# A change to a kernel

A Trainium2 kernel in raw Bass. Each change is traced through the code before it is run; then its result is given, and at the end why.

## The inputs

From the reference program:

~~~python
kernel_name = 'mk_xattn_ffn_d2_seqx_r8_9e25c6'
~~~

The reference program's inputs, by name, type and shape:

~~~text
x: float32 [4, 256, 128]
ctx_768: float32 [4, 256, 96]
L0_xattn_Wq: float32 [128, 128]
L0_xattn_bq: float32 [128]
L0_xattn_Wk: float32 [96, 128]
L0_xattn_bk: float32 [128]
L0_xattn_Wv: float32 [96, 128]
L0_xattn_bv: float32 [128]
L0_ffn_gate_w: float32 [64, 128]
L0_ffn_gate_b: float32 [64]
L0_ffn_w1: float32 [64, 88, 128]
L0_ffn_w2: float32 [64, 128, 88]
L0_ffn_w3: float32 [64, 88, 128]
L0_ffn_ws1: float32 [176, 128]
L0_ffn_ws2: float32 [128, 176]
L0_ffn_ws3: float32 [176, 128]
L1_xattn_Wq: float32 [128, 128]
L1_xattn_bq: float32 [128]
L1_xattn_Wk: float32 [128, 96]
L1_xattn_bk: float32 [128]
L1_xattn_Wv: float32 [128, 96]
L1_xattn_bv: float32 [128]
L1_xattn_Wo: float32 [128, 128]
L1_xattn_bo: float32 [128]
L1_ffn_Wr: float32 [128, 8]
L1_ffn_W1: float32 [8, 128, 512]
L1_ffn_b1: float32 [8, 512]
L1_ffn_W2: float32 [8, 512, 128]
L1_ffn_b2: float32 [8, 128]
~~~

## The kernel

This version passes the check below. Parts that the changes do not touch are left out, as marked.

~~~python
from contextlib import ExitStack
import concourse.bass as bass
from concourse import mybir
F32 = mybir.dt.float32
F32R = mybir.dt.float32r
BF16 = mybir.dt.bfloat16
F16 = mybir.dt.float16
I32 = mybir.dt.int32
U32 = mybir.dt.uint32
ALU = mybir.AluOpType
ACT = mybir.ActivationFunctionType
X = mybir.AxisListType.X
P = 128
T = 1024
NC = T // P
NB = 4
TB = T // NB
KV = 256
CD = 96
EPS = 1e-5
E0, K0, CAP0, I0 = 64, 6, 64, 88
SI = 2 * I0
GE = 8
NG = E0 // GE
GS = GE * CAP0
NPAIR = GS // P
NH, HD = 16, 8
PARTS_Q = (0, 1, 2, 0, 1, 2, 0, 1)
PARTS_K = (0, 0, 0, 1, 1, 1, 2, 2)
NCOMB = len(PARTS_Q)
KROWS = NCOMB * HD
VW = HD + 1
RING0 = 3
WCOLS = GE * (SI + P)
NPROB = 8
LAG = 17
TAIL_AT = {"transposes": 22, "division": 22, "normed transposes": 24, "normed copy": 24,
           "output": 26, "residual": 26}
TAIL_STEP = 6
TAIL_LAST = {6: dict(zip(TAIL_AT, (65, 65, 66, 66, 67, 67))),
             7: dict(zip(TAIL_AT, (66, 66, 67, 67, 68, 68)))}
NORMED_BANK = [7] * 7 + [4]
STATISTICS, NORMALISE, NORM_T, NORMED, OPERANDS = (48, 68), (49, 70), (54, 70), (54, 70), (54, 71)
ROUTER_LOGITS, ROUTER_SUB, ROUTER_EXP, ROUTER_CHOICES = (56, 72), (56, 72), (57, 73), (58, 73)
ROUTER_RANKS, ROUTER_WEIGHTS, ROUTER_T, ROUTER_WT = (60, 74), (60, 75), (63, 76), (63, 76)
ROUTER_BANK, ROUTER_BANK_T, SUM_BANK = (1, 7), (0, 7), (7, 1, 2)
LAST_CHUNKS = ((0, 4), (4, 2), (6, 2))
TILE0 = NB * NH
QS = [(0, 0), (1, 0), (0, 1), (1, 1)] + [(e, h2) for e in range(2, 8) for h2 in range(2)]
def rows_at(q):
    return min(4 * q + 5, 62)
SCALE1 = 1.0 / float(HD) ** 0.5
SLOTS = LAG + 64 + 64 + 2
# ... lines 54 to 56 left out
NF = F1 // P
A_WQ0, A_WQ1, A_WO1, A_GATE, A_WS1, A_WS3, A_WR, A_END = 0, 128, 256, 384, 448, 624, 800, 808
B_BQ0, B_BQ1, B_B1, B_B2, B_END = 0, 1, 2, 34, 42
def view(ap, *dims):
    return bass.AP(ap.tensor, ap.offset, [list(ap.ap[0])] + [list(d) for d in dims])
def build(nc, x_in, ctx_in, packa_in, packc_in, bias_in, gateb_in, bo_in, ws2_in, w13_in, w2_in,
          ew1_in, ew2_in, out):
    with ExitStack() as ctx:
        def sb(name, shape, dt=F32):
            return ctx.enter_context(nc.sbuf_tensor(name, shape, dt))
        def sem(name):
            return ctx.enter_context(nc.semaphore(name))
        def sems(name, n):
            return [sem(f"{name}{i}") for i in range(n)]
        bank = [ctx.enter_context(nc.psum_tensor(f"bank{i}", [P, 512], F32)) for i in range(8)]
        ident = sb("ident", [P, P])
# ... lines 73 to 114 left out
        equal, before = (ra[:, :].bitcast(BF16).rearrange("p (h a c e) -> p a h c e", h=2, a=2,
                                                          c=4)[:, i] for i in range(2))
        rk = sb("rk", [P, NG, NC, GE, 2], BF16)
        NW = 5
        sparts = sb("sparts", [P, NC, E0, NW], BF16)
        sres = sb("sres", [P, NC, E0])
        hs = [qbuf[0:I0, :], kbuf[0:I0, :]]
        SH_BANKS = [(6, 5), (0, 1), (6, 5), (0, 1)]
        GATE_BANK = [4, 7]
        def w13(e):
            at = (e // GE) % RING0 * WCOLS + (e % GE) * SI
            return big[:, at:at + SI]
        def w2(e):
            at = (e // GE) % RING0 * WCOLS + GE * SI + (e % GE) * P
            return big[0:I0, at:at + P]
        xb = ctxT[:, :].rearrange("p (a s) -> p a s", a=2)
        PTs = splits
# ... lines 132 to 154 left out
        NA = 3
# ... lines 156 to 170 left out
        xn_dram = nc.dram_tensor("normalised", [T, P], F32, kind="Internal").ap()
        kscratch = nc.dram_tensor("k_parts", [3, P, T], BF16, kind="Internal").ap()
        qscratch = nc.dram_tensor("q_parts", [NB, 3, P, TB], BF16, kind="Internal").ap()
        ld_x, ld_ctx, ld_packa, ld_packc, ld_small = (
            sem("ld_x"), sem("ld_ctx"), sem("ld_packa"), sem("ld_packc"), sem("ld_small"))
        ld_w0, ld_w1 = sems("ld_w0_", NG), sems("ld_w1_", E1)
        c_row, c_all = sem("c_row"), sem("c_all")
        dve_step, pool_step = sem("dve_step"), sem("pool_step")
        ln_var, ln_rstd, ln_out, ln_tps, ln_tsb = (
            sem("ln_var"), sem("ln_rstd"), sem("ln_out"), sem("ln_tps"), sem("ln_tsb"))
        k0_ps, k0_sb, v0_ps, v0_sb = sem("k0_ps"), sem("k0_sb"), sem("v0_ps"), sem("v0_sb")
        k1_ps, k1_hi, k1_res, k1_mid, k1_lo = (
# ... lines 183 to 191 left out
        e_P, e_W, e_id, e_xb, e_xgT, e_T, e_PTa, e_PTv = (
            sem("e_P"), sem("e_W"), sem("e_id"), sem("e_xb"), sem("e_xgT"), sem("e_T"), sem("e_PTa"), sem("e_PTv"))
        xn_out, e_xg = sem("xn_out"), sems("e_xg", NG)
        e_H, e_sil, e_gv, e_gTp, e_gT = (
            sem("e_H"), sem("e_sil"), sem("e_gv"), sem("e_gTp"), sem("e_gT"))
        e_Y, e_yh, e_yl, e_comb = sem("e_Y"), sem("e_yh"), sem("e_yl"), sem("e_comb")
        z_sb, z_T, x2_sb = sem("z_sb"), sem("z_T"), sem("x2_sb")
        q1_ps, q1_f, q1_hi, q1_res, q1_mid, q1_lo = (
            sem("q1_ps"), sem("q1_f"), sem("q1_hi"), sem("q1_res"), sem("q1_mid"), sem("q1_lo"))
        qd_out, qs_in, nm_in = sems("qd_out", NB), sems("qs_in", NB), sems("nm_in", 2 * NB)
        a_zero, a_S, a_max, a_nmp, a_nmTp, a_nmT, a_ST, a_exp = (
            sem("a_zero"), sem("a_S"), sem("a_max"), sem("a_nmp"), sem("a_nmTp"), sem("a_nmT"),
            sem("a_ST"), sem("a_exp"))
        a_O, a_oun, a_oT, a_on, a_onTp, a_onT, a_out, x3_sb = (
            sem("a_O"), sem("a_oun"), sem("a_oT"), sem("a_on"), sem("a_onTp"), sem("a_onT"),
            sem("a_out"), sem("x3_sb"))
        r_x, r_ps, r_sub, r_exp, r_oh, r_rank, r_wp, r_wTp, r_wT = (
            sem("r_x"), sem("r_ps"), sem("r_sub"), sem("r_exp"), sem("r_oh"), sem("r_rank"),
            sem("r_wp"), sem("r_wTp"), sem("r_wT"))
        f_w1, f_w2, f_H, f_act, f_hi, f_lo, f_Y, f_bc, f_wbc, f_yw, f_acc = (
            sem("f_w1"), sem("f_w2"), sem("f_H"), sem("f_act"), sem("f_hi"), sem("f_lo"), sem("f_Y"),
            sem("f_bc"), sem("f_wbc"), sem("f_yw"), sem("f_acc"))
        f_oT, x4_sb, st_out = sem("f_oT"), sem("x4_sb"), sem("st_out")
        def half(h2):
            return slice(h2 * 512, h2 * 512 + 512)
        def chunk(c):
            return slice(c * P, (c + 1) * P)
        def batch(b):
            return slice(b * TB, (b + 1) * TB)
        LN_CHUNKS = ([range(0, 4), range(4, 8)] * 2 + [range(2 * b, 2 * b + 2) for b in range(NB)]
                     + [range(0, 4), range(4, 8)])
        LN_BANK = [0, 1, 2, 3, 4, 5, 4, 5, 0, 7]
        Z_BANK = [2, 3, 0, 1]
        def ln_before(step):
            return max([s + 1 for s in range(step) if set(LN_CHUNKS[s]) & set(LN_CHUNKS[step])],
                       default=0)
        NT = 2 * E1 * NF
        def query_rest(b):
            return (ra, rb)[b // 2][:, b % 2 * TB:(b % 2 + 1) * TB]
        def shared_silu(i):
            return xb[0:I0, i % 2, :]
        def tail_chunk(step, e):
            for c in range(NC):
                if TAIL_LAST[c][step] == e if c in TAIL_LAST else (
                        NH * (c // 2) + TAIL_AT[step] + TAIL_STEP * (c % 2) == e):
                    return c
            return None
        VALUES1_AT = (3, 5)
        block = ctx.enter_context(nc.Block())
        @block.sync
        def _(sp):
            def group_weights(g):
                at = g % RING0 * WCOLS
                es = slice(g * GE, (g + 1) * GE)
                sp.dma_start(big[:, at:at + GE * SI].rearrange("p (e i) -> p e i", e=GE),
                             w13_in[:, es, :]).then_inc(ld_w0[g], 16)
                sp.dma_start(big[0:I0, at + GE * SI:at + WCOLS].rearrange("p (e d) -> p e d", e=GE),
                             w2_in[:, es, :]).then_inc(ld_w0[g], 16)
            def expert_weights(e):
                sp.dma_start(ew[:, e % RING1, 0, :], ew1_in[:, e, :]).then_inc(ld_w1[e], 16)
                sp.dma_start(ew[:, e % RING1, 1, :].rearrange("p (f d) -> p f d", f=NF),
                             ew2_in[:, e, :, :]).then_inc(ld_w1[e], 16)
            sp.dma_start(ctxT[0:CD, :], ctx_in).then_inc(ld_ctx, 16)
            sp.dma_start(packc[:, :, :], packc_in).then_inc(ld_packc, 16)
            sp.dma_start(x[:, :, :], x_in.rearrange("(c p) d -> p c d", p=P)).then_inc(ld_x, 16)
            sp.dma_start(packa[:, :], packa_in).then_inc(ld_packa, 16)
            sp.dma_start(biases[:, :], bias_in).then_inc(ld_small, 16)
# ... lines 259 to 271 left out
            for h2 in range(2):
                sp.wait_ge(ln_out, 3 + h2)
                sp.dma_start(xn_dram.rearrange("(c p) d -> p c d", p=P)[:, 4 * h2:4 * h2 + 4, :],
                             xn[:, 4 * h2:4 * h2 + 4, :]).then_inc(xn_out, 16)
            for g in range(RING0, NG):
                sp.wait_ge(e_Y, g - RING0 + 1)
                group_weights(g)
            sp.wait_ge(e_T, NPAIR * (NG - NG % 3))
            for e in range(RING1):
                expert_weights(e)
            def queries_stacked(b):
                sp.wait_ge(q1_hi, b + 1)
                sp.wait_ge(q1_mid, b + 1)
                sp.dma_start(qscratch[b, 0:2].rearrange("j p t -> p j t"),
                             parts[:, 0:2, batch(b)]).then_inc(qd_out[b], 16)
                sp.wait_ge(q1_lo, b + 1)
                sp.dma_start(qscratch[b, 2], parts[:, 2, batch(b)]).then_inc(qd_out[b], 16)
                sp.wait_ge(qd_out[b], 32)
                rows = qscratch[b].rearrange("j (d h) t -> (j d) h t", d=HD)
                for i in range(0, NCOMB, 3):
                    n = min(3, NCOMB - i)
                    sp.dma_start(qs[i * HD:(i + n) * HD, b, :, :], rows[0:n * HD]
                                 ).then_inc(qs_in[b], 16)
            def maxima_stacked(k):
                b, hs8 = k // 2, slice(k % 2 * 8, k % 2 * 8 + 8)
                sp.wait_ge(a_nmT, k + 1)
                for part in range(3):
                    sp.dma_start(qs[KROWS + part:KROWS + part + 1, b, hs8, :],
                                 nmT[k % 2][part * 8:(part + 1) * 8, batch(b)]
                                 ).then_inc(nm_in[k], 16)
            queries_stacked(0)
            queries_stacked(1)
            sp.wait_ge(c_all, 1 + NB)
            for k in range(2 * NB):
                maxima_stacked(k)
                if k < 2:
                    queries_stacked(2 + k)
            for e in range(RING1, E1):
                sp.wait_ge(f_w2, e - RING1 + 1)
                expert_weights(e)
            for i, (c, n) in enumerate(LAST_CHUNKS):
                sp.wait_ge(x4_sb, i + 1)
                sp.dma_start(out.rearrange("(c p) d -> p c d", p=P)[:, c:c + n, :],
                             x[:, c:c + n, :]).then_inc(st_out, 16)
            sp.wait_ge(st_out, 16 * len(LAST_CHUNKS))
        @block.gpsimd
        def _(pool):
            steps = [0]
            def chained(ins):
                steps[0] += 1
                ins.then_inc(pool_step, 1)
                pool.wait_ge(pool_step, steps[0])
            pool.memset(ctxT[CD:CD + 1, :], 1.0).then_inc(c_row, 1)
            pool.wait_ge(c_row, 1)
            pool.memset(mhalf[:, :], -0.5)
            pool.memset(zero[:, :], 0.0)
            pool.memset(ident[:, :], 0.0)
            pool.memset(identb[:, :], 0.0)
            chained(pool.memset(ones[:, :], 1.0))
            chained(pool.memset(selw[:, :, :], 0.0))
            pool.affine_select(out=ident[:, :], in_=ident[:, :], compare_op=ALU.not_equal, fill=1.0,
                               base=0, pattern=[[-1, P]], channel_multiplier=1)
            pool.affine_select(out=identb[:, :], in_=identb[:, :], compare_op=ALU.not_equal,
                               fill=1.0, base=0, pattern=[[-1, P]], channel_multiplier=1)
# ... lines 336 to 338 left out
            chained(pool.tensor_copy(iota_e[:, :], iota_i[:, :]))
            pool.tensor_scalar(iota_s[:, :], iota_e[:, :], 1.0, None, ALU.add).then_inc(c_all, 1)
            def power(step):
                n = len(LN_CHUNKS[step])
                cs = slice(LN_CHUNKS[step][0], LN_CHUNKS[step][0] + n)
                pool.wait_ge(ln_var, step + 1)
                if ln_before(step):
                    pool.wait_ge(ln_out, ln_before(step))
                pool.tensor_tensor(out=rstd[:, cs], in0=veps[:, cs], in1=mhalf[:, 0:n],
                                   op=ALU.pow).then_inc(ln_rstd, 1)
            power(0)
            power(1)
            pool.wait_ge(ln_rstd, 2)
            pool.iota(token_i[:, :, 0], pattern=[[P, NC]], base=0, channel_multiplier=0)
            chained(pool.iota(token_i[:, :, 1], pattern=[[0, NC]], base=0, channel_multiplier=1))
# ... lines 354 to 363 left out
            chained(pool.memset(ks[KROWS:P, :, :].bitcast(F32), 0.0))
            power(2)
            power(3)
            pool.wait_ge(ln_rstd, 4)
            for h2 in range(2):
                cs = slice(4 * h2, 4 * h2 + 4)
                pool.wait_ge(g_score, h2 + 1)
                chained(pool.tensor_copy(sparts[:, cs, :, 0], score[:, cs, :]))
                chained(pool.tensor_tensor(out=sres[:, cs, :], in0=score[:, cs, :],
                                           in1=sparts[:, cs, :, 0], op=ALU.subtract))
                chained(pool.tensor_copy(sparts[:, cs, :, 1], sres[:, cs, :]))
                pool.tensor_tensor(out=sparts[:, cs, :, 2], in0=sres[:, cs, :],
                                   in1=sparts[:, cs, :, 1], op=ALU.subtract).then_inc(g_parts, 1)
            pool.wait_ge(g_parts, 2)
            for i in range(4):
                part = hs[i // 2][:, half(i % 2)]
                pool.wait_ge(sh_sil, i + 1)
                pool.tensor_tensor(out=part, in0=part, in1=shared_silu(i),
                                   op=ALU.mult).then_inc(sh_sb, 1)
            pool.wait_ge(sh_sb, 4)
            pool.wait_ge(xn_out, 32)
            for g in range(NG):
                pool.wait_ge(e_id, g + 1)
                if g >= 2:
                    pool.wait_ge(e_xgT, g - 1)
                for j in range(NPAIR):
                    pool.indirect_dma_start(
                        out=xg[:, g % 2, j, :], out_offset=None, in_=xn_dram,
                        in_offset=bass.IndirectOffsetOnAxis(
                            ap=slot_token[:, g % 3, j:j + 1], axis=0)).then_inc(e_xg[g], 16)
            ones_pair = 0x3F803F80
            chained(pool.memset(ks[KROWS:KROWS + 3, :, :].bitcast(I32), ones_pair))
            def query_zeros(b):
                n = NH * TB // 2
                pool.memset(big[KROWS:P, b * n:(b + 1) * n], 0.0).then_inc(c_all, 1)
            pool.wait_ge(e_Y, NG - 2)
            query_zeros(3)
            pool.wait_ge(e_Y, NG)
            for b in range(3):
                query_zeros(b)
            pool.wait_ge(c_all, 1 + NB)
            for step in range(4, 8):
                power(step)
            pool.wait_ge(ln_out, 8)
            pool.wait_ge(ld_small, 64)
            pool.tensor_tensor(out=x[:, :, :], in0=x[:, :, :], in1=view(bo[:, :], (0, NC), (1, P)),
                               op=ALU.add).then_inc(x2_sb, 1)
            def maxima_parts(k):
                cs, h8 = slice(2 * (k // 2), 2 * (k // 2) + 2), slice(k % 2 * 8, k % 2 * 8 + 8)
                pool.wait_ge(a_max, 8 * (k + 1))
                chained(pool.tensor_copy(nmp[:, cs, k % 2, 0, :], nm1[:, cs, h8]))
                chained(pool.tensor_tensor(out=nmr[:, cs, h8], in0=nm1[:, cs, h8],
                                           in1=nmp[:, cs, k % 2, 0, :], op=ALU.subtract))
                chained(pool.tensor_copy(nmp[:, cs, k % 2, 1, :], nmr[:, cs, h8]))
                pool.tensor_tensor(out=nmp[:, cs, k % 2, 2, :], in0=nmr[:, cs, h8],
                                   in1=nmp[:, cs, k % 2, 1, :],
                                   op=ALU.subtract).then_inc(a_nmp, 1)
            def split_weights(e, i):
                high, low, done, split = ((w1h, w1l, f_H, f_w1), (w2h, w2l, f_Y, f_w2))[i]
                pool.wait_ge(ld_w1[e], 32)
                if e >= 2:
                    pool.wait_ge(done, NF * (1 + max(QS.index((e - 2, h2)) for h2 in range(2))))
                chained(pool.tensor_copy(high[:, e % 2, :], ew[:, e % RING1, i, :]))
                pool.tensor_tensor(out=low[:, e % 2, :], in0=ew[:, e % RING1, i, :],
                                   in1=high[:, e % 2, :].bitcast(F32),
                                   op=ALU.subtract).then_inc(split, 1)
            pool.wait_ge(e_comb, NG - 1 + NB)
            for k in range(2 * NB):
                maxima_parts(k)
                if k < 4:
                    split_weights(k // 2, k % 2)
            power(8)
            power(9)
            for e in range(2, E1):
                for i in range(2):
                    split_weights(e, i)
        @block.scalar
        def _(a):
# ... lines 442 to 448 left out
            def first_keys1(h2):
                a.wait_ge(k1_ps, h2 + 1)
                a.copy(parts[:, 0, half(h2)], bank[h2][:, :]).then_inc(k1_hi, 1)
            def values1(h2):
                a.wait_ge(v1_ps, h2 + 1)
                for c in range(4):
                    ins = a.copy(vaug[:, 4 * h2 + c, :, 0:HD],
                                 bank[2 + h2][:, chunk(c)].rearrange("p (h d) -> p h d", h=NH))
                ins.then_inc(v1_sb, 1)
            def norm_transposed(step):
                a.wait_ge(ln_tps, step + 1)
                at, n = LN_CHUNKS[step][0] * P, len(LN_CHUNKS[step]) * P
                a.copy(xnT[:, at:at + n], bank[LN_BANK[step]][:, 0:n]).then_inc(ln_tsb, 1)
            norm_transposed(0)
            norm_transposed(1)
            def exp0(c):
                a.wait_ge(m0_sb, c + 1)
                a.activation(prob0[:, c, :], bank[4 + c % 2][:, 0:KV], ACT.Exp,
                             bias=nm0[:, c:c + 1], accum_out=sum0[:, c:c + 1]).then_inc(p0_sb, 1)
# ... lines 468 to 479 left out
            def shared_activation(i):
                a.wait_ge(sh_ps, i + 1)
                if i >= 2:
                    a.wait_ge(sh_sb, i - 1)
                a.activation(shared_silu(i), bank[SH_BANKS[i][0]][0:I0, :], ACT.Silu)
                a.copy(hs[i // 2][:, half(i % 2)], bank[SH_BANKS[i][1]][0:I0, :]
                       ).then_inc(sh_sil, 1)
            a.wait_ge(c_all, 1)
            a.copy(vaug[:, :, :, HD:HD + 1],
                   ones[:, :].rearrange("p (c h o) -> p c h o", c=NC, h=NH)).then_inc(v1_sb, 1)
# ... lines 490 to 498 left out
            def gathered(g):
                a.wait_ge(e_xgT, g + 1)
                if g >= 2:
                    a.wait_ge(e_H, 2 * (g - 1))
                a.copy(xb[:, g % 2, :], bank[7][:, :]).then_inc(e_xb, 1)
            def dispatch_odd(g, j):
                a.wait_ge(e_T, NPAIR * g + j + 1)
                if g >= 1:
                    a.wait_ge(e_comb, g)
                a.copy(PTs[:, j, :], bank[4][:, :].bitcast(BF16)).then_inc(e_PTa, 1)
            dispatch_odd(0, 1)
            gathered(0)
            for g in range(NG):
                for p2 in range(2):
                    a.wait_ge(e_H, 2 * g + p2 + 1)
                    if g >= 1:
                        a.wait_ge(e_gv, g)
                    a.activation(sil[:, 2 * p2:2 * p2 + 2, :],
                                 bank[5 + p2][:, 0:2 * SI].rearrange(
                                     "p (j i) -> p j i", j=2)[:, :, 0:I0],
                                 ACT.Silu).then_inc(e_sil, 1)
                if g + 1 < NG:
                    gathered(g + 1)
                if g >= 1:
# ... lines 523 to 526 left out
                dispatch_odd(g, 3)
                a.wait_ge(e_Y, g + 1)
                a.copy(yh, bank[7][:, :].rearrange("p (j d) -> p j d", j=NPAIR)).then_inc(e_yh, 1)
            for b in range(NB):
                a.wait_ge(e_comb, NG + b)
                a.copy(xnT[:, batch(b)], bank[b % 2][:, b // 2 * TB:(b // 2 + 1) * TB]
                       ).then_inc(z_sb, 1)
            def query_parts(b):
                a.wait_ge(q1_f, b + 1)
                a.copy(parts[:, 0, batch(b)], qf[:, batch(b)]).then_inc(q1_hi, 1)
                a.wait_ge(q1_res, b + 1)
                a.copy(parts[:, 1, batch(b)], query_rest(b)).then_inc(q1_mid, 1)
# ... lines 539 to 607 left out
        def _(pe):
            def mm(out_, lhsT, rhs, start=True, stop=True):
                return pe.matmul(out_, lhsT, rhs, start=start, stop=stop, skip_group_check=True)
            pe.wait_ge(ld_ctx, 16)
            pe.wait_ge(ld_packc, 16)
            pe.wait_ge(c_row, 1)
            ctxr = ctxT[0:CD + 1, :]
            def context_keys(first, w, done):
                for h2 in range(2):
                    mm(bank[first + h2][:, :], packc[:, w, :], ctxr[:, half(h2)]).then_inc(done, 1)
            def context_values(first, w, done, chunks=range(NC)):
                for c in chunks:
                    ins = mm(bank[first + c // 4][:, chunk(c % 4)], ctxr[:, chunk(c)],
                             packc[:, w, :])
                    if c % 4 == 3:
                        ins.then_inc(done, 1)
            context_keys(0, 0, k0_ps)
            context_values(2, 1, v0_ps)
            def norm_transposes(step):
                pe.wait_ge(ln_out, step + 1)
                if step in (2, 3):
                    pe.wait_ge(v1_sb, step - 1)
                if step == 8:
                    pe.wait_ge(a_max, NB * NH)
                for i, c in enumerate(LN_CHUNKS[step]):
                    ins = pe.transpose(bank[LN_BANK[step]][:, chunk(i)], xn[:, c, :], ident[:, :])
                ins.then_inc(ln_tps, 1)
            pe.wait_ge(c_all, 1)
            pe.wait_ge(k0_sb, 2)
            norm_transposes(0)
# ... lines 638 to 644 left out
            def scores0(c):
                if c % 4 == 0:
                    pe.wait_ge(q0_sb, c // 4 + 1)
                if c >= 2:
                    pe.wait_ge(p0_sb, c - 1)
                mm(bank[4 + c % 2][:, 0:KV], q0T[:, chunk(c)], k0T[:, batch(c // 2)]
                   ).then_inc(s0_ps, 1)
            def values0(c):
                pe.wait_ge(t0_sb, c + 1)
                if c >= 2:
                    pe.wait_ge(x1_sb, c - 1)
                else:
                    pe.wait_ge(k1_res, c + 1)
                b = c // 2
                mm(bank[c % 2][:, 0:P], probT0[:, c, 0:P], v0[:, 2 * b, :], stop=False)
                mm(bank[c % 2][:, 0:P], probT0[:, c, P:KV], v0[:, 2 * b + 1, :],
                   start=False).then_inc(o0_ps, 1)
# ... lines 662 to 680 left out
            def gate_logits(h2):
                pe.wait_ge(ln_tsb, 2 + h2 + 1)
                for c in range(4 * h2, 4 * h2 + 4):
                    ins = mm(bank[GATE_BANK[h2]][:, c * E0:(c + 1) * E0], xnT[:, chunk(c)],
                             packa[:, A_GATE:A_GATE + E0])
                ins.then_inc(g_ps, 1)
            def gate_ranks(h2):
                pe.wait_ge(g_sel, h2 + 1)
                for c in range(4 * h2, 4 * h2 + 4):
                    o = bank[GATE_BANK[h2]][:, c * E0:(c + 1) * E0]
                    for cc in range(c):
                        mm(o, ones[:, :], selb[:, cc, :], start=(cc == 0), stop=False)
                    ins = mm(o, tri[:, :], selb[:, c, :], start=(c == 0))
                ins.then_inc(g_rank, 1)
            def shared_hidden(i):
                ih, h2 = i // 2, i % 2
                b1, b3 = SH_BANKS[i]
                if i == 0:
                    pe.wait_ge(p0_sb, NC)
                    pe.wait_ge(t0_sb, NC)
                mm(bank[b1][0:I0, :], packa[:, A_WS1 + ih * I0:A_WS1 + (ih + 1) * I0],
                   xnT[:, half(h2)])
                mm(bank[b3][0:I0, :], packa[:, A_WS3 + ih * I0:A_WS3 + (ih + 1) * I0],
                   xnT[:, half(h2)]).then_inc(sh_ps, 1)
            def two_batches(tokens, i):
                return view(tokens[:, batch(i)], (2 * TB, 2), (1, TB))
            def shared_outputs(i):
                for ih in range(2):
                    mm(bank[i][:, :], ws2[:, ih, :], two_batches(hs[ih], i),
                       start=(ih == 0), stop=False)
# ... lines 711 to 722 left out
            def onehot(g, c, j):
                return onehots[g % 3][:, c * GS + j * P:c * GS + (j + 1) * P]
            def gathered_transposes(g):
                pe.wait_ge(e_xg[g], 16 * NPAIR)
                if g >= 2:
                    pe.wait_ge(e_yl, g - 1)
                for j in range(NPAIR):
                    ins = pe.transpose(bank[7][:, chunk(j)], xg[:, g % 2, j, :], ident[:, :])
                ins.then_inc(e_xgT, 1)
            def combine(g, b=None):
                pe.wait_ge(e_PTa, 2 * (g + 1))
                pe.wait_ge(e_PTv, 2 * (g + 1))
                for i in range(2) if b is None else [b % 2]:
                    for y, ready in ((yh, e_yh), (yl, e_yl)):
                        pe.wait_ge(ready, g + 1)
                        for j in range(NPAIR):
                            if b is None:
                                out_, slots = bank[i][:, :], two_batches(PTs[:, j, :], i)
                            else:
                                out_ = bank[i][:, b // 2 * TB:(b // 2 + 1) * TB]
                                slots = PTs[:, j, batch(b)]
                            ins = mm(out_, y[:, j, :], slots, start=False,
                                     stop=(g == NG - 1 and j == NPAIR - 1 and y is yl))
                ins.then_inc(e_comb, 1)
            def slot_numbers(g):
                pe.wait_ge(e_P, NC * (g + 1))
                if g >= 1:
                    pe.wait_ge(e_id, g)
                for j in range(NPAIR):
                    for c in range(NC):
                        ins = mm(bank[2][:, 2 * NW * j:2 * NW * (j + 1)], onehot(g, c, j),
                                 sparts[:, c, g * GE + 2 * j:g * GE + 2 * j + 2, :].rearrange(
                                     "p e k -> p (e k)"), start=(c == 0), stop=(c == NC - 1))
                ins.then_inc(e_W, 1)
            def hidden(g):
                pe.wait_ge(e_xb, g + 1)
                pe.wait_ge(ld_w0[g], 32)
                if g >= 1:
                    pe.wait_ge(e_gv, g)
                for j in range(NPAIR):
                    for s in range(2):
                        ins = mm(bank[5 + j // 2][64 * s:64 * s + 64, (j % 2) * SI:(j % 2 + 1) * SI],
                                 xb[:, g % 2, j * P + 64 * s:j * P + 64 * s + 64],
                                 w13(g * GE + 2 * j + s))
                    if j % 2:
                        ins.then_inc(e_H, 1)
            def dispatch_transposes(g, j):
                if 2 * g + j // 2:
                    pe.wait_ge((e_PTv, e_PTa)[j % 2], 2 * g + j // 2)
                for c in range(NC):
                    ins = pe.transpose(bank[3 + j % 2][:, :].bitcast(BF16)[:, chunk(c)],
                                       onehot(g, c, j), identb[:, :])
                ins.then_inc(e_T, 1)
            def hidden_transposes(g):
                pe.wait_ge(e_gv, g + 1)
                if g + 1 < NG:
                    pe.wait_ge(e_xb, g + 2)
                else:
                    pe.wait_ge(e_yl, g)
                for j in range(NPAIR):
                    ins = pe.transpose(bank[7][0:I0, chunk(j)], gv[:, j, :], ident[:, :])
                ins.then_inc(e_gTp, 1)
            def outputs(g):
                pe.wait_ge(e_gT, g + 1)
                for j in range(NPAIR):
                    for s in range(2):
                        ins = mm(bank[7][64 * s:64 * s + 64, chunk(j)],
                                 gT[:, j, 64 * s:64 * s + 64], w2(g * GE + 2 * j + s))
                ins.then_inc(e_Y, 1)
            pe.wait_ge(g_parts, 2)
            slot_numbers(0)
# ... lines 794 to 800 left out
            gathered_transposes(0)
            for g in range(NG):
                hidden(g)
                if g >= 1:
                    dispatch_transposes(g, 0)
                    combine(g - 1)
                if g + 1 < NG:
                    gathered_transposes(g + 1)
                if g >= 1:
                    dispatch_transposes(g, 1)
                if g + 2 < NG:
                    slot_numbers(g + 2)
                hidden_transposes(g)
# ... lines 814 to 816 left out
            def sum_transposes0(b):
                pe.wait_ge(z_sb, b + 1)
                for i in range(2):
                    ins = pe.transpose(bank[Z_BANK[b]][:, chunk(i)], xnT[:, chunk(2 * b + i)],
                                       ident[:, :])
                ins.then_inc(z_T, 1)
            for b in range(NB):
                if b >= 2:
                    pe.wait_ge(z_sb, b - 1)
                combine(NG - 1, b)
                if b >= 1:
                    sum_transposes0(b - 1)
            sum_transposes0(NB - 1)
            def queries1(b):
                pe.wait_ge(ln_tsb, 4 + b + 1)
                if b >= 2:
                    pe.wait_ge(q1_f, b - 1)
                mm(bank[6 + b % 2][:, 0:TB], packa[:, A_WQ1:A_WQ1 + P], xnT[:, batch(b)]
                   ).then_inc(q1_ps, 1)
            norm_transposes(4)
            norm_transposes(5)
            queries1(0)
            queries1(1)
            for b in (2, 3):
                norm_transposes(4 + b)
                queries1(b)
            transposed = {"maxima": 0, "outputs": 0}
            def max_scores(m):
                b, hp, i = m // NH, m % NH // 2, m % 2
                if m >= 2:
                    pe.wait_ge(a_max, m - 1)
                if m % NH == 0:
                    pe.wait_ge(qs_in[b], 48)
                for j in range(2):
                    h = 2 * hp + j
                    ins = mm(bank[m % 2][:, j * KV:(j + 1) * KV], qs[:, b, h, chunk(i)],
                             ks[:, h, batch(b)])
                ins.then_inc(a_S, 1)
            def maxima_transposes(k):
                pe.wait_ge(a_nmp, k + 1)
                if transposed["outputs"]:
                    pe.wait_ge(a_on, transposed["outputs"])
                transposed["maxima"] += 1
                for i in range(2):
                    ins = pe.transpose(bank[4][0:24, :].bitcast(BF16)[:, chunk(i)],
                                       nmp[:, 2 * (k // 2) + i, k % 2, :, :].rearrange(
                                           "p j h -> p (j h)"),
                                       identb[:, :])
                ins.then_inc(a_nmTp, 1)
            def exp_scores(e):
                b, h = e // NH, e % NH
                if h % 8 == 0:
                    pe.wait_ge(nm_in[e // 8], 48)
                if e >= 2:
                    pe.wait_ge(a_exp, e - 1)
                for kc in range(2):
                    ins = mm(bank[2 + e % 2][:, kc * TB:(kc + 1) * TB],
                             ks[:, h, chunk(2 * b + kc)], qs[:, b, h, :])
                ins.then_inc(a_ST, 1)
            def head_values(hg, kc):
                b, g4 = hg // 4, hg % 4
                if hg == 0:
# ... lines 879 to 881 left out
                    pe.wait_ge(a_oun, hg // 2 - 1)
                for i in range(4):
                    h = 4 * g4 + i
                    ins = mm(bank[5 + g4 // 2][32 * i:32 * i + VW,
                                               (g4 % 2) * TB:(g4 % 2 + 1) * TB],
                             vaug[:, 2 * b + kc, h, :],
                             prob1[:, (4 * hg + i) % NPROB, kc * TB:(kc + 1) * TB],
                             start=(kc == 0), stop=(kc == 1))
                if kc == 1:
                    ins.then_inc(a_O, 1)
            def output_transposes(c):
                b, i = c // 2, c % 2
                pe.wait_ge(a_oun, 2 * b + 2)
                pe.wait_ge(a_nmT, transposed["maxima"])
                if c >= 1:
                    pe.wait_ge(a_on, c)
                transposed["outputs"] += 1
                for g4 in range(4):
                    at = g4 * TB + i * P
                    ins = pe.transpose(bank[4][:, chunk(g4)], oun[:, at:at + P], ident[:, :])
                ins.then_inc(a_oT, 1)
            def normed_transposes(c):
                pe.wait_ge(a_on, c + 1)
                if 1 <= c < NC - 1:
                    pe.wait_ge(x3_sb, c)
                pe.transpose(bank[NORMED_BANK[c]][:, 0:P], onrm[:, c, :], ident[:, :]).then_inc(a_onTp, 1)
            def attention_out(c):
                pe.wait_ge(a_onT, c + 1)
                mm(bank[NORMED_BANK[c]][:, 0:P], onT[:, chunk(c)], packa[:, A_WO1:A_WO1 + P]).then_inc(a_out, 1)
            pe.wait_ge(c_all, 1 + NB)
            pe.wait_ge(v1_sb, 3)
            pe.wait_ge(ks_in, 16 * NCOMB)
            def router_logits(h2):
                pe.wait_ge(ln_tsb, 8 + h2 + 1)
                if h2 == 0:
                    pe.wait_ge(a_max, NB * NH)
                for c in range(4 * h2, 4 * h2 + 4):
                    ins = mm(bank[ROUTER_BANK[h2]][:, c * E1:(c + 1) * E1], xnT[:, chunk(c)],
                             packa[:, A_WR:A_WR + E1])
                ins.then_inc(r_ps, 1)
            def router_ranks(h2):
                pe.wait_ge(r_oh, h2 + 1)
                for c in range(4 * h2, 4 * h2 + 4):
                    o = bank[ROUTER_BANK[h2]][:, c * 2 * E1:(c + 1) * 2 * E1]
                    for cc in range(c):
                        mm(o, ones[:, :], roh[:, cc, :, :].rearrange("p k e -> p (k e)"),
                           start=(cc == 0), stop=False)
                    ins = mm(o, tri[:, :], roh[:, c, :, :].rearrange("p k e -> p (k e)"),
                             start=(c == 0))
                ins.then_inc(r_rank, 1)
            def router_transposes(h2):
                pe.wait_ge(r_wp, h2 + 1)
                for c in range(4 * h2, 4 * h2 + 4):
                    ins = pe.transpose(
                        bank[ROUTER_BANK_T[h2]][0:3 * E1, :].bitcast(BF16)[:, chunk(c)],
                        wparts[:, c, :, :].rearrange("p k e -> p (k e)"), identb[:, :])
                ins.then_inc(r_wTp, 1)
            def ffn_hidden(n):
                q, f = n // NF, n % NF
# ... lines 941 to 973 left out
            def weight_rows(q):
                e, h2 = QS[q]
                pe.wait_ge(r_wT, h2 + 1)
                if q < 2:
                    pe.wait_ge(a_oun, 2 * NB)
                else:
                    pe.wait_ge(f_wbc, q - 1)
                mm(bank[5 + q % 2][:, :], selw[:, e, :], wT[:, half(h2)]).then_inc(f_bc, 1)
            def sum_transposes(i):
                first, n = LAST_CHUNKS[i]
                pe.wait_ge(f_acc, 2 * (E1 - 1) - 1 + i)
                if i == 0:
                    pe.wait_ge(r_wT, 2)
                for c in range(n):
                    ins = pe.transpose(bank[SUM_BANK[i]][:, chunk(c)],
                                       accT[:, chunk(first + c)], ident[:, :])
                ins.then_inc(f_oT, 1)
            tail_steps = {"transposes": output_transposes, "normed transposes": normed_transposes,
                          "output": attention_out}
            for s in range(SLOTS):
# ... lines 994 to 1007 left out
                for h2 in range(2):
                    for at, step in ((NORM_T, norm_transposes), (ROUTER_LOGITS, router_logits),
                                     (ROUTER_RANKS, router_ranks),
                                     (ROUTER_T, router_transposes)):
                        if e == at[h2]:
                            step(8 + h2 if step is norm_transposes else h2)
                for hg in range(4 * NB):
                    for kc in range(2):
# ... lines 1016 to 1025 left out
        def _(v):
            steps = [0]
            def chained(ins):
                steps[0] += 1
                ins.then_inc(dve_step, 1)
                v.wait_ge(dve_step, steps[0])
            def statistics(step):
                cs = LN_CHUNKS[step]
                for c in cs:
                    ins = v.bn_stats(st[:, c, :], x[:, c, :])
                chained(ins)
                for c in cs:
                    ins = v.bn_aggr(mv[:, c, :], st[:, c, :])
                chained(ins)
                v.tensor_scalar(veps[:, cs[0]:cs[-1] + 1], mv[:, cs[0]:cs[-1] + 1, 1], EPS, None,
                                ALU.add).then_inc(ln_var, 1)
            def normalise(step):
                v.wait_ge(ln_rstd, step + 1)
                if ln_before(step):
                    v.wait_ge(ln_tps, ln_before(step))
                for c in LN_CHUNKS[step]:
                    ins = v.tensor_scalar(xn[:, c, :], x[:, c, :], mv[:, c, 0:1], rstd[:, c:c + 1],
                                          ALU.subtract, ALU.mult)
                ins.then_inc(ln_out, 1)
# ... lines 1050 to 1054 left out
            def keys1_residual(h2):
                v.wait_ge(k1_hi, h2 + 1)
                v.tensor_tensor(out=(ra, rb)[h2][:, :], in0=bank[h2][:, :],
                                in1=parts[:, 0, half(h2)], op=ALU.subtract).then_inc(k1_res, 1)
            def keys1_last(h2):
                v.wait_ge(k1_mid, h2 + 1)
                v.tensor_tensor(out=parts[:, 2, half(h2)], in0=(ra, rb)[h2][:, :],
                                in1=parts[:, 1, half(h2)], op=ALU.subtract).then_inc(k1_lo, 1)
# ... lines 1063 to 1067 left out
            def maximum0(c):
                v.wait_ge(s0_ps, c + 1)
                v.tensor_reduce(nm0[:, c:c + 1], bank[4 + c % 2][:, 0:KV], X, ALU.max,
                                negate=True).then_inc(m0_sb, 1)
            def residual1(c):
                v.wait_ge(p0_sb, c + 1)
                chained(v.reciprocal(rs0[:, c:c + 1], sum0[:, c:c + 1]))
                v.wait_ge(o0_ps, c + 1)
                v.scalar_tensor_tensor(out=x[:, c, :], in0=bank[c % 2][:, 0:P],
                                       scalar=rs0[:, c:c + 1], in1=x[:, c, :], op0=ALU.mult,
                                       op1=ALU.add).then_inc(x1_sb, 1)
# ... lines 1079 to 1095 left out
            def gate_less_maximum(h2):
                cs = slice(4 * h2, 4 * h2 + 4)
                logits = bank[GATE_BANK[h2]][:, h2 * 256:(h2 + 1) * 256].rearrange(
                    "p (c e) -> p c e", c=4)
                v.wait_ge(g_ps, h2 + 1)
                chained(v.tensor_reduce(nmg[:, cs], logits, X, ALU.max, negate=True))
                v.tensor_tensor(out=gate_tmp(ra, h2), in0=logits,
                                in1=view(nmg[:, cs], (1, 4), (0, E0)), op=ALU.add
                                ).then_inc(g_sub, 1)
            def gate_tmp(t, h2):
                return t[:, h2 * 256:(h2 + 1) * 256].rearrange("p (c e) -> p c e", c=4)
            def gate_choices(h2):
                cs, first = slice(4 * h2, 4 * h2 + 4), 4 * h2
# ... lines 1109 to 1136 left out
            def gate_slots(h2):
                v.wait_ge(g_rank, h2 + 1)
                for c in range(4 * h2, 4 * h2 + 4):
                    ins = v.tensor_tensor(
                        out=view(rk[:, 0, c, 0, 0:1], (NC * GE * 2, NG), (2, GE), (1, 2)),
                        in0=view(bank[GATE_BANK[h2]][:, c * E0:c * E0 + 1],
                                 (GE, NG), (1, GE), (0, 2)),
                        in1=view(selb[:, c, 0:1], (GE, NG), (1, GE), (0, 2)), op=ALU.mult)
                chained(ins)
            v.wait_ge(x1_sb, NC)
# ... lines 1147 to 1153 left out
            def dispatch(g, chunks=range(NC)):
                if g >= 3:
                    v.wait_ge(e_T, NPAIR * (g - 2))
                n, c = len(chunks), chunks[0]
                v.tensor_tensor(out=view(onehots[g % 3][:, c * GS:c * GS + 1], (CAP0, n * GE),
                                         (2, CAP0 // 2), (1, 2)),
                                in0=view(rk[:, g, c, 0, 0:1], (2, n * GE), (0, CAP0 // 2), (1, 2)),
                                in1=view(iota_s[:, 0:1], (0, n * GE), (2, CAP0 // 2), (1, 2)),
                                op=ALU.is_equal).then_inc(e_P, n)
            dispatch(0, range(0, 4))
            gate_slots(1)
            def slot_values(g):
                v.wait_ge(e_W, g + 1)
                for s in range(2):
                    ps = slice(64 * s, 64 * s + 64)
                    v.reduce_sum(wslot[ps, g % 3, :],
                                 view(bank[2][ps, NW * s:NW * s + 1], (2 * NW, NPAIR), (1, 3)), X)
                    ins = v.reduce_sum(
                        token_f[ps, :],
                        view(bank[2][ps, NW * s + 3:NW * s + 4], (2 * NW, NPAIR), (1, 2)), X)
                chained(ins)
                v.tensor_copy(slot_token[:, g % 3, :], token_f[:, :]).then_inc(e_id, 1)
            def dispatch_even(g, j):
                v.wait_ge(e_T, NPAIR * g + j + 1)
                if g >= 1:
                    v.wait_ge(e_comb, g)
                v.tensor_copy(PTs[:, j, :], bank[3][:, :].bitcast(BF16)).then_inc(e_PTv, 1)
# ... lines 1181 to 1186 left out
            dispatch(2)
            for g in range(NG):
                v.wait_ge(e_id, g + 1)
                v.wait_ge(e_sil, 2 * g + 2)
# ... lines 1191 to 1198 left out
                if g >= 1:
                    dispatch_even(g, 0)
                if g + 2 < NG:
                    slot_values(g + 2)
                dispatch_even(g, 2)
                v.wait_ge(e_yh, g + 1)
                v.tensor_tensor(out=yl, in0=bank[7][:, :].rearrange("p (j d) -> p j d", j=NPAIR),
                                in1=yh.bitcast(F32), op=ALU.subtract).then_inc(e_yl, 1)
                if g + 3 < NG:
                    dispatch(g + 3)
            def residual2(b):
                v.wait_ge(z_T, b + 1)
                xb2 = x[:, 2 * b:2 * b + 2, :]
                v.tensor_tensor(out=xb2, in0=xb2,
                                in1=bank[Z_BANK[b]][:, 0:TB].rearrange(
                                    "p (c d) -> p c d", c=2), op=ALU.add).then_inc(x2_sb, 1)
            def statistics2(b):
                v.wait_ge(x2_sb, b + 1)
                statistics(4 + b)
            def queries(b):
                v.wait_ge(q1_ps, b + 1)
                v.tensor_scalar(qf[:, batch(b)], bank[6 + b % 2][:, 0:TB],
                                biases[:, B_BQ1:B_BQ1 + 1], SCALE1, ALU.add,
                                ALU.mult).then_inc(q1_f, 1)
            def query_residual(b):
                v.wait_ge(q1_hi, b + 1)
                v.tensor_tensor(out=query_rest(b), in0=qf[:, batch(b)], in1=parts[:, 0, batch(b)],
                                op=ALU.subtract).then_inc(q1_res, 1)
            def query_last(b):
                v.wait_ge(q1_mid, b + 1)
                v.tensor_tensor(out=parts[:, 2, batch(b)], in0=query_rest(b),
                                in1=parts[:, 1, batch(b)], op=ALU.subtract).then_inc(q1_lo, 1)
# ... lines 1231 to 1248 left out
            def operands(h2):
                v.wait_ge(ln_tsb, 8 + h2 + 1)
                chained(v.tensor_copy(xTh[:, half(h2)], xnT[:, half(h2)]))
                v.tensor_tensor(out=xTl[:, half(h2)], in0=xnT[:, half(h2)],
                                in1=xTh[:, half(h2)].bitcast(F32), op=ALU.subtract
                                ).then_inc(r_x, 1)
            def router_less_maximum(h2):
                cs = slice(4 * h2, 4 * h2 + 4)
                logits = bank[ROUTER_BANK[h2]][:, h2 * 4 * E1:(h2 + 1) * 4 * E1].rearrange(
                    "p (c e) -> p c e", c=4)
                v.wait_ge(r_ps, h2 + 1)
                chained(v.tensor_reduce(rsum[:, cs], logits, X, ALU.max, negate=True))
                v.tensor_tensor(out=rp[:, cs, :], in0=logits, in1=view(rsum[:, cs], (1, 4), (0, E1)),
                                op=ALU.add).then_inc(r_sub, 1)
# ... lines 1263 to 1303 left out
            def weighted(q, at=0, n=512):
                e, h2 = QS[q]
                acc = accT[:, h2 * 512 + at:h2 * 512 + at + n]
                v.wait_ge(f_Y, NF * (q + 1))
                v.wait_ge(f_wbc, q + 1)
                v.scalar_tensor_tensor(out=acc if e == 0 else ywt[:, h2, at:at + n],
                                       in0=bank[3 + q % 2][:, at:at + n],
                                       scalar=biases[:, B_B2 + e:B_B2 + e + 1],
                                       in1=wbc[:, q % 2, at:at + n], op0=ALU.add,
                                       op1=ALU.mult).then_inc(f_yw, 1)
            def summed(q, at=0, n=512):
                e, h2 = QS[q]
                acc = accT[:, h2 * 512 + at:h2 * 512 + at + n]
                if e >= 1:
                    v.wait_ge(f_yw, q + 1 + at // n)
                    if sums[0]:
                        v.wait_ge(f_acc, sums[0])
                    sums[0] += 1
                    v.tensor_tensor(out=acc, in0=acc, in1=ywt[:, h2, at:at + n],
                                    op=ALU.add).then_inc(f_acc, 1)
# ... lines 1324 to 1383 left out
            def layer_sum(i):
                c, n = LAST_CHUNKS[i]
                v.wait_ge(f_oT, i + 1)
                v.tensor_tensor(out=x[:, c:c + n, :], in0=x[:, c:c + n, :],
                                in1=bank[SUM_BANK[i]][:, 0:n * P].rearrange(
                                    "p (c d) -> p c d", c=n), op=ALU.add).then_inc(x4_sb, 1)
# ... lines 1390 to 1396 left out
def kernel(**inputs):
# ... lines 1398 to 1402 left out
    def by_feature(w):
        return w.reshape(-1, NH, HD).transpose(0, 2, 1).reshape(-1, P)
    arrays = {
        "x": a["x"].reshape(T, P),
# ... lines 1407 to 1427 left out
    args = [nc.dram_tensor(k, v.shape, mybir.dt.from_np(v.dtype), kind="ExternalInput").ap()
            for k, v in arrays.items()]
    args.append(nc.dram_tensor("out_x", (T, P), F32, kind="ExternalOutput").ap())
    build(nc, *args)
    r = run_bass_kernel_spmd(nc, [arrays], core_ids=[0])
    return r.results[0]["out_x"].reshape(a["x"].shape)
~~~

## The check

Each version is built for the chip and then run in the instruction-level simulator with its race detector on. The run must end, and the outputs must be finite and agree with the reference within bounds. A version can fail by a data race, a semaphore race, a deadlock, NaN or inf, wrong values, a read of memory that it has not written, or a refusal by the build. The simulator fills memory that was never written with NaN and refuses most reads of bytes that still belong to an earlier tile.

## Change 1, to the kernel above

~~~diff
--- before.py
+++ after.py
@@ -226,6 +226,8 @@
             return max([s + 1 for s in range(step) if set(LN_CHUNKS[s]) & set(LN_CHUNKS[step])],
                        default=0)
         NT = 2 * E1 * NF
+        def zeros_done(b):
+            return 1 + NB if b == 3 else 3 + b
         def query_rest(b):
             return (ra, rb)[b // 2][:, b % 2 * TB:(b % 2 + 1) * TB]
         def shared_silu(i):
@@ -301,8 +303,8 @@
                                  ).then_inc(nm_in[k], 16)
             queries_stacked(0)
             queries_stacked(1)
-            sp.wait_ge(c_all, 1 + NB)
             for k in range(2 * NB):
+                sp.wait_ge(c_all, zeros_done(k // 2))
                 maxima_stacked(k)
                 if k < 2:
                     queries_stacked(2 + k)
@@ -398,12 +400,14 @@
                 pool.memset(big[KROWS:P, b * n:(b + 1) * n], 0.0).then_inc(c_all, 1)
             pool.wait_ge(e_Y, NG - 2)
             query_zeros(3)
+            pool.wait_ge(e_Y, NG - 1)
+            query_zeros(0)
             pool.wait_ge(e_Y, NG)
-            for b in range(3):
+            for step in range(4, 8):
+                power(step)
+            for b in (1, 2):
                 query_zeros(b)
             pool.wait_ge(c_all, 1 + NB)
-            for step in range(4, 8):
-                power(step)
             pool.wait_ge(ln_out, 8)
             pool.wait_ge(ld_small, 64)
             pool.tensor_tensor(out=x[:, :, :], in0=x[:, :, :], in1=view(bo[:, :], (0, NC), (1, P)),
@@ -846,6 +850,7 @@
                 if m >= 2:
                     pe.wait_ge(a_max, m - 1)
                 if m % NH == 0:
+                    pe.wait_ge(c_all, zeros_done(b))
                     pe.wait_ge(qs_in[b], 48)
                 for j in range(2):
                     h = 2 * hp + j
@@ -908,7 +913,6 @@
             def attention_out(c):
                 pe.wait_ge(a_onT, c + 1)
                 mm(bank[NORMED_BANK[c]][:, 0:P], onT[:, chunk(c)], packa[:, A_WO1:A_WO1 + P]).then_inc(a_out, 1)
-            pe.wait_ge(c_all, 1 + NB)
             pe.wait_ge(v1_sb, 3)
             pe.wait_ge(ks_in, 16 * NCOMB)
             def router_logits(h2):
~~~

### Trace

1. The hunks, in order.
- Hunk 1 adds `zeros_done(b)`: 5 for b = 3, otherwise 3, 4, 5 for b = 0, 1, 2. These are values of `c_all`.
- Hunk 2 (SP) replaces the single `c_all >= 5` wait by `c_all >= zeros_done(k // 2)` before each `maxima_stacked(k)`, which writes `qs` rows 64 to 66.
- Hunk 3 (Pool) issues `query_zeros(0)` after `e_Y >= 7`, moves `power(4..7)` before `query_zeros(1)` and `query_zeros(2)`, and keeps `pool.wait_ge(c_all, 1 + NB)` after them. It touches `big[64:128, ...]`, `rstd`, `c_all`, `ln_rstd`.
- Hunk 4 (PE) adds `c_all >= zeros_done(b)` in `max_scores` at m = 0, 16, 32, 48.
- Hunk 5 (PE) removes `c_all >= 5` before the `SLOTS` loop.

2. Bytes of each memset. n = 16 × 256 // 2 = 2048, so batch b covers columns 2048b to 2048b + 2047 of partitions 64 to 127. WCOLS = 8 × (176 + 128) = 2432. Ring slot 0 is columns 0 to 2431, slot 1 is 2432 to 4863, slot 2 is 4864 to 7295. The declarations of `big` and `qs` are left out. The memset width is counted in elements of `big`, the same unit as WCOLS.

3. Can `query_zeros(0)` run at `e_Y >= 7`? It writes columns 0 to 2047, all in slot 0. Groups 0, 3 and 6 use slot 0. `outputs(6)` brings `e_Y` to 7, and `hidden(6)` is an earlier matmul on PE. The Trainium skill, "TensorE: Matmul & The Clock Gate", states that matmuls start and end in program order, so both readers are finished. The load of group 6 was awaited by `pe.wait_ge(ld_w0[g], 32)`. Group 7 sits in slot 1, from column 2432, outside the memset. Batch 1 (2048 to 4095) overlaps slot 1 and stays behind `pool.wait_ge(e_Y, NG)`. No conflict on `big`.

4. Is there a cycle from moving `power(4..7)` ahead of the last two memsets? `power(step)` waits for `ln_var` and `ln_out`. These come from `statistics2` and `normalise`, which rest on `z_T`, `x2_sb` and `ln_tps`. The PE producers `sum_transposes0` and `norm_transposes(4..7)` come before the `SLOTS` loop and carry no `c_all` wait above 1. SP issues `queries_stacked(0)` and `(1)` before its first `c_all` wait. The order of DVE calls after `query_last` is left out. The printed lines give no cycle.

5. The increments of `c_all`, in Pool issue order: `iota_s` (1), `query_zeros(3)` (2), `query_zeros(0)` (3), `query_zeros(1)` (4), `query_zeros(2)` (5). The counts match `zeros_done` if completion follows issue order. The old code awaited only 1 and 5. Value 5 needs all increments and does not depend on order. The new code awaits 3 and 4, from PE (m = 0, m = 16) and SP (k = 0, 1 and k = 2, 3).

6. Value 3: can another increment supply it? Between `query_zeros(3)` and `query_zeros(0)` stands only `pool.wait_ge(e_Y, NG - 1)`, which is not a wait on either memset. Between `query_zeros(0)` and `query_zeros(1)` stand `e_Y >= 8` and the waits in `power`: `ln_var` 5 to 8 and `ln_out`. None of these is a wait on `c_all`. Pool never waits on `c_all >= 2` or `>= 3`. `ln_out` follows `ln_rstd` from `power`, which is a later Pool instruction. The Trainium skill, "GPSIMD Engine Reference", states strict order per Q7 core only, with no barrier between cores. That chain orders the memset of batch 0 only through queue position, so for value 3 the evidence is weak, not closed.

7. Value 4: `for b in (1, 2): query_zeros(b)` issues two memsets back to back with no wait between them, each adding 1 to `c_all`. PE at m = 16 waits `c_all >= 4` and then reads `qs[:, 1, h, ...]` over all partitions, including the rows this memset zeroes. SP at k = 2 waits for the same value and writes rows 64 to 66 of batch 1. No semaphore orders the increment of `query_zeros(1)` before that of `query_zeros(2)`. Either can be the fourth. Other places in this kernel, such as `chained(...)` and `pool.wait_ge(c_row, 1)`, put such a wait between Pool instructions, and the new lines have none. This is a wait that different increments can meet.

8. Removed waits. Hunk 5's wait is replaced per batch in `max_scores`. `exp_scores` follows `nm_in`, which follows SP's own `c_all` wait. Batch 3 waits for 5 and is covered by all memsets. The stacking DMAs in `queries_stacked` write rows 0 to 63 only, apart from the memset rows. The `SLOTS` loop body is partly left out.

9. Weighing. The slot arithmetic of steps 2 and 3 closes, and step 4 finds no deadlock. The open point is the partial counts on `c_all`. The wait for 3 comes first and is ambiguous unless queue order is taken as completion order. The wait for 4 has two unordered increments behind it. A data race on `qs` rows 64 to 127 would follow from the same ambiguity and ranks second. A pass needs Pool increments to count as ordered by the queue alone. The forecast is a semaphore race on `c_all`.

Verdict before the run: it fails with a semaphore race (chance of passing: 50 in 100).

### Result

The version failed with a data race.

~~~text
RaceCondition: Serialization hazard (Pool instruction with Q7 core 0 writing SBUF partitions 64-79 then Pool instruction with Q7 core 4 writing SBUF partitions 64-79): the earlier instruction is Pool instruction #78 and engine Pool is only synchronized with Pool instructions through #76 when the current instruction issues; two Q7 cores both reading, or both writing, the same 16 SBUF partitions at the same time can corrupt data and hang the Pool engine (seen on trn2 hardware). Make the Pool engine wait for the earlier instruction's completion before it issues the current one.
Earlier instruction:
I-405 :  PL Memset wait:S[e_Y]>=7 out=[dt.float32@big_set+524288:[[8192, 64], [1, 2048]]] mode=Const constant=0  update:S[c_all]++1
Current instruction:
I-409 :  PL TensorTensor wait:S[ln_out]>=3 out=[dt.float32@rstd_set:[[8, 128], [1, 2]]] in=[dt.float32@veps_set:[[8, 128], [1, 2]], dt.float32@mhalf_set:[[4, 128], [1, 2]]] op=AluOpType.pow  update:S[ln_rstd]++1
~~~

## Trying a fix

The earlier line, `I-405`, is `query_zeros(0)`, Pool #78. Its memset starts at partition 64, so Q7 core 0 writes partitions 64-79. The current line, `I-409`, is `power(4)`: it covers 128 partitions, so core 4 writes the same 64-79. Pool is synchronized only through #76. Moving the `power` loop ahead of `pool.wait_ge(c_all, 1 + NB)` removed the separating wait. A completion wait must follow `query_zeros(0)`; count 3 also covers `query_zeros(3)`. The `ln_out` wait comes from DVE and does not cover the memset. The reverse pair has the same slip: `power(7)` precedes `query_zeros(1)`, which needs `ln_rstd` at 8. Separately, step 7's pair needs a wait after each memset, so that count 4 cannot include `query_zeros(2)` in place of `query_zeros(1)`.

~~~diff
--- before.py
+++ after.py
@@ -403,10 +403,12 @@
             pool.wait_ge(e_Y, NG - 1)
             query_zeros(0)
+            pool.wait_ge(c_all, zeros_done(0))
             pool.wait_ge(e_Y, NG)
             for step in range(4, 8):
                 power(step)
+            pool.wait_ge(ln_rstd, 8)
             for b in (1, 2):
                 query_zeros(b)
-            pool.wait_ge(c_all, 1 + NB)
+                pool.wait_ge(c_all, zeros_done(b))
             pool.wait_ge(ln_out, 8)
             pool.wait_ge(ld_small, 64)
~~~

Counts 3, 4 and 5 now each finish the memsets behind them before Pool goes on, and `ln_rstd` at 8 finishes `power(7)` before the partition numbering changes again. Every new wait is on an earlier Pool increment, so no cycle is added. The last wait for 5 stays as `zeros_done(2)`. The remaining risk is an access hidden by the first error, likely in left-out lines that had leaned on the old PE wait for 5. Chance of passing: 88 in 100.

The patched version passed the check.

The run confirms the patch as a whole, not each wait alone, and not on a chip. It closes the fault in both directions but adds more order than needed. "step 7's pair needs a wait after each memset" is too strong: `query_zeros(1)` and `query_zeros(2)` both start at partition 64, so each Q7 core handles them in order. The wait between them gives up their overlap; the early memset and the moved `power` calls remain.

## Why change 1 failed

The rule comes from the message: two Q7 cores may not both write, or both read, the same 16 partitions unless Pool waits for the earlier instruction, even when the tensors differ. Before the change, `pool.wait_ge(c_all, 1 + NB)` stood between the memsets and `power(4..7)`.

The Trainium skill, "GPSIMD Engine Reference", states that consecutive Pool instructions are no barrier between cores. On trn2, such an overlap has been seen to corrupt data and hang the engine; whether the cores meet depends on timing, and this version was not run on a chip.

The trace in hindsight. Step 6 wrote "Pool never waits on `c_all >= 2` or `>= 3`" but used it only for semaphore counts. It never compared `big[KROWS:P, ...]` with the 128-partition `rstd[:, cs]`. Step 8, "Removed waits", omitted that hunk 3 takes `power(4..7)` out from behind `pool.wait_ge(c_all, 1 + NB)`, which the diff prints.

Step 6 is also false in "`ln_out` follows `ln_rstd` from `power`, which is a later Pool instruction": `ln_before` gives 3, 3, 4, 4 for steps 4 to 7, which rest on `power(2)` and `power(3)`, issued before both memsets.

Step 7's "Either can be the fourth", on which step 9's forecast of a semaphore race rests, does not hold. Both memsets cover partitions 64 to 127, so the strict order per Q7 core that step 6 cites puts the first one's completion before the second's. The same order holds between `query_zeros(0)` and `query_zeros(1)`, so step 9's "The wait for 3 comes first and is ambiguous" does not hold either. The patched version puts a wait after each of these memsets, so its pass does not test these points.

To carry over. When Pool instructions are reordered, list the Pool self-waits that each moved instruction leaves behind. Where two Pool instructions, next to each other or not, both write or both read the same partitions through operands that start at different partitions, such as a memset from partition 64 and a 128-partition op, look for a completion wait in both directions, even if the tensors differ.
